# Pair loop rolled back into a hardware loop; causal mask of the row-maximum pass moved from TensorE into a fused VectorE instruction

A Trainium2 kernel in raw Bass, reviewed for correctness before it was run.

## The reference

~~~python
import numpy as np
import jax
import jax.numpy as jnp
def _softmax(x, axis=-1):
    return jax.nn.softmax(x, axis=axis)
def _gelu(x):
    return jax.nn.gelu(x, approximate=True)
def _silu(x):
    return jax.nn.silu(x)
def _sigmoid(x):
    return jax.nn.sigmoid(x)
def _layernorm(x, axis=-1, eps=1e-05):
    m = jnp.mean(x, axis=axis, keepdims=True)
    v = jnp.var(x, axis=axis, keepdims=True)
    return (x - m) / jnp.sqrt(v + eps)
def _scatter_add(tgt, idx, src, axis=0):
    return tgt.at[idx].add(src)
def _segment_sum(src, seg, n):
    return jax.ops.segment_sum(src, seg, n)
kernel_name = 'mk_seq_preln_d1_jaxref_r8_b6d8a0'
def setup_inputs(seed: int=0):
    np.random.seed(seed)
    _w = jnp.asarray
    def _L0_attn_setup():
        import math
        import jax, jax.numpy as jnp
        import numpy as np
        N_HEADS = 16
        ROPE_BASE = 10000.0
        def rotate_half(x):
            x_even = x[..., ::2]
            x_odd = x[..., 1::2]
            return jnp.stack((-x_odd, x_even), axis=-1).reshape(x.shape)
        def rope_cache(seq_len, head_dim, dtype):
            pos = jnp.arange(seq_len, dtype=jnp.float32)
            freqs = 1.0 / ROPE_BASE ** (jnp.arange(0, head_dim, 2, dtype=jnp.float32) / head_dim)
            angles = pos[:, None] * freqs[None, :]
            cos = jnp.repeat(jnp.cos(angles), 2, axis=-1).astype(dtype)
            sin = jnp.repeat(jnp.sin(angles), 2, axis=-1).astype(dtype)
            return (cos, sin)
        key = jax.random.key(seed)
        ks = jax.random.split(key, 5)
        B, S, D = (2, 256, 128)
        scale = 1.0 / math.sqrt(D)
        return {'x': jax.random.normal(ks[0], (B, S, D), dtype=jnp.float32), 'wq': jax.random.normal(ks[1], (D, D), dtype=jnp.float32) * scale, 'wk': jax.random.normal(ks[2], (D, D), dtype=jnp.float32) * scale, 'wv': jax.random.normal(ks[3], (D, D), dtype=jnp.float32) * scale, 'wo': jax.random.normal(ks[4], (D, D), dtype=jnp.float32) * scale}
    _L0_attn_in = _L0_attn_setup()
    def _L0_ffn_setup():
        import jax, jax.numpy as jnp
        import numpy as np
        DIM = 128
        DEPTH = 2
        HEADS = 8
        DIM_HEAD = 64
        WINDOW = 64
        INNER = HEADS * DIM_HEAD
        HID = int(DIM * 4 * 2 / 3)
        B, N = (2, 1024)
        QK_SCALE = 8.0
        def shift_token(t):
            t1, t2 = jnp.split(t, 2, axis=-1)
            t2 = jnp.pad(t2, ((0, 0), (1, 0), (0, 0)))[:, :-1]
            return jnp.concatenate([t1, t2], axis=-1)
        def l2norm(t):
            return t / jnp.clip(jnp.linalg.norm(t, axis=-1, keepdims=True), 1e-12)
        def rotate_half(x):
            x1, x2 = jnp.split(x, 2, axis=-1)
            return jnp.concatenate([-x2, x1], axis=-1)
        def rotary_xpos(q, k):
            n = q.shape[-2]
            half_idx = jnp.arange(0, DIM_HEAD, 2, dtype=jnp.float32)
            inv_freq = 1.0 / 10000.0 ** (half_idx / DIM_HEAD)
            t = jnp.arange(n, dtype=jnp.float32)
            freqs = t[:, None] * inv_freq[None, :]
            freqs = jnp.concatenate([freqs, freqs], axis=-1)
            base = (half_idx + 0.4 * DIM_HEAD) / (1.4 * DIM_HEAD)
            power = (t - n // 2) / float(WINDOW // 2)
            scale = base[None, :] ** power[:, None]
            scale = jnp.concatenate([scale, scale], axis=-1)
            cos, sin = (jnp.cos(freqs), jnp.sin(freqs))
            q = q * cos * scale + rotate_half(q) * sin * scale
            k = k * cos / scale + rotate_half(k) * sin / scale
            return (q, k)
        def local_attention(q, k, v):
            b, h, n, d = q.shape
            w = n // WINDOW
            bq = q.reshape(b, h, w, WINDOW, d) * QK_SCALE
            bk = k.reshape(b, h, w, WINDOW, d)
            bv = v.reshape(b, h, w, WINDOW, d)
            def look_around(t):
                p = jnp.pad(t, ((0, 0), (0, 0), (1, 0), (0, 0), (0, 0)))
                return jnp.concatenate([p[:, :, :w], p[:, :, 1:]], axis=3)
            bk, bv = (look_around(bk), look_around(bv))
            bt = jnp.arange(n).reshape(w, WINDOW)
            btp = jnp.pad(bt, ((1, 0), (0, 0)), constant_values=-1)
            btk = jnp.concatenate([btp[:w], btp[1:]], axis=1)
            sim = jnp.einsum('bhwid,bhwjd->bhwij', bq, bk)
            i = bt[:, :, None]
            j = btk[:, None, :]
            mask = (i < j) | (i > j + WINDOW) | (j == -1)
            sim = jnp.where(mask, -jnp.finfo(sim.dtype).max, sim)
            attn = jax.nn.softmax(sim, axis=-1)
            out = jnp.einsum('bhwij,bhwjd->bhwid', attn, bv)
            return out.reshape(b, h, n, d)
        def _layer(x, wqkv, qs, ksc, wo, lg, lb, w1, b1, w2, b2):
            b, n, _ = x.shape
            h = shift_token(x)
            qkv = h @ wqkv
            q, k, v = jnp.split(qkv, 3, axis=-1)
            to_heads = lambda t: t.reshape(b, n, HEADS, DIM_HEAD).transpose(0, 2, 1, 3)
            q, k, v = (to_heads(q), to_heads(k), to_heads(v))
            q = l2norm(q) * qs
            k = l2norm(k) * ksc
            q, k = rotary_xpos(q, k)
            o = local_attention(q, k, v)
            o = o.transpose(0, 2, 1, 3).reshape(b, n, INNER)
            x = x + o @ wo
            h = shift_token(x)
            mu = h.mean(-1, keepdims=True)
            var = h.var(-1, keepdims=True)
            h = (h - mu) / jnp.sqrt(var + 1e-05) * lg + lb
            h = h @ w1 + b1
            a, g = jnp.split(h, 2, axis=-1)
            h = a * jax.nn.gelu(g, approximate=False)
            x = x + h @ w2 + b2
            return x
        key = jax.random.key(seed)
        ks = jax.random.split(key, 6)
        return {'x': jax.random.normal(ks[0], (B, N, DIM), jnp.float32), 'wqkv': jax.random.normal(ks[1], (DEPTH, DIM, 3 * INNER), jnp.float32) * 0.02, 'q_scale': jnp.ones((DEPTH, DIM_HEAD), jnp.float32), 'k_scale': jnp.ones((DEPTH, DIM_HEAD), jnp.float32), 'wo': jax.random.normal(ks[2], (DEPTH, INNER, DIM), jnp.float32) * 0.02, 'ln_g': jnp.ones((DEPTH, DIM), jnp.float32), 'ln_b': jnp.zeros((DEPTH, DIM), jnp.float32), 'w1': jax.random.normal(ks[3], (DEPTH, DIM, 2 * HID), jnp.float32) * 0.02, 'b1': jnp.zeros((DEPTH, 2 * HID), jnp.float32), 'w2': jax.random.normal(ks[4], (DEPTH, HID, DIM), jnp.float32) * 0.02, 'b2': jnp.zeros((DEPTH, DIM), jnp.float32)}
    _L0_ffn_in = _L0_ffn_setup()
    _d = {'L0_attn_x': _L0_attn_in['x'], 'L0_attn_wq': _L0_attn_in['wq'], 'L0_attn_wk': _L0_attn_in['wk'], 'L0_attn_wv': _L0_attn_in['wv'], 'L0_attn_wo': _L0_attn_in['wo'], 'L0_ffn_wqkv': _L0_ffn_in['wqkv'], 'L0_ffn_q_scale': _L0_ffn_in['q_scale'], 'L0_ffn_k_scale': _L0_ffn_in['k_scale'], 'L0_ffn_wo': _L0_ffn_in['wo'], 'L0_ffn_ln_g': _L0_ffn_in['ln_g'], 'L0_ffn_ln_b': _L0_ffn_in['ln_b'], 'L0_ffn_w1': _L0_ffn_in['w1'], 'L0_ffn_b1': _L0_ffn_in['b1'], 'L0_ffn_w2': _L0_ffn_in['w2'], 'L0_ffn_b2': _L0_ffn_in['b2']}
    _x0 = _d['L0_attn_x']
    _d['L0_attn_x'] = jax.random.normal(jax.random.fold_in(jax.random.key(seed), 1), (16, 512, 128), dtype=_x0.dtype)
    del _x0
    return _d
def reference(L0_attn_x, L0_attn_wq, L0_attn_wk, L0_attn_wv, L0_attn_wo, L0_ffn_wqkv, L0_ffn_q_scale, L0_ffn_k_scale, L0_ffn_wo, L0_ffn_ln_g, L0_ffn_ln_b, L0_ffn_w1, L0_ffn_b1, L0_ffn_w2, L0_ffn_b2):
    def _L0_attn_ref(x, wq, wk, wv, wo):
        import math
        import jax, jax.numpy as jnp
        import numpy as np
        N_HEADS = 16
        ROPE_BASE = 10000.0
        def rotate_half(x):
            x_even = x[..., ::2]
            x_odd = x[..., 1::2]
            return jnp.stack((-x_odd, x_even), axis=-1).reshape(x.shape)
        def rope_cache(seq_len, head_dim, dtype):
            pos = jnp.arange(seq_len, dtype=jnp.float32)
            freqs = 1.0 / ROPE_BASE ** (jnp.arange(0, head_dim, 2, dtype=jnp.float32) / head_dim)
            angles = pos[:, None] * freqs[None, :]
            cos = jnp.repeat(jnp.cos(angles), 2, axis=-1).astype(dtype)
            sin = jnp.repeat(jnp.sin(angles), 2, axis=-1).astype(dtype)
            return (cos, sin)
        B, S, D = x.shape
        H = N_HEADS
        hd = D // H
        def split_heads(t):
            return t.reshape(B, S, H, hd).transpose(0, 2, 1, 3)
        q = split_heads(x @ wq.T)
        k = split_heads(x @ wk.T)
        v = split_heads(x @ wv.T)
        cos, sin = rope_cache(S, hd, x.dtype)
        cos = cos[None, None]
        sin = sin[None, None]
        q = q * cos + rotate_half(q) * sin
        k = k * cos + rotate_half(k) * sin
        scores = jnp.einsum('bhqd,bhkd->bhqk', q, k) / math.sqrt(hd)
        causal_mask = jnp.triu(jnp.ones((S, S), dtype=bool), k=1)
        scores = jnp.where(causal_mask, jnp.finfo(scores.dtype).min, scores)
        pattern = jax.nn.softmax(scores, axis=-1)
        head_out = jnp.einsum('bhqk,bhkd->bhqd', pattern, v)
        merged = head_out.transpose(0, 2, 1, 3).reshape(B, S, D)
        out = merged @ wo.T
        return out
    def _L0_ffn_ref(x, wqkv, q_scale, k_scale, wo, ln_g, ln_b, w1, b1, w2, b2):
        import jax, jax.numpy as jnp
        import numpy as np
        DIM = 128
        DEPTH = 2
        HEADS = 8
        DIM_HEAD = 64
        WINDOW = 64
        INNER = HEADS * DIM_HEAD
        HID = int(DIM * 4 * 2 / 3)
        B, N = (2, 1024)
        QK_SCALE = 8.0
        def shift_token(t):
            t1, t2 = jnp.split(t, 2, axis=-1)
            t2 = jnp.pad(t2, ((0, 0), (1, 0), (0, 0)))[:, :-1]
            return jnp.concatenate([t1, t2], axis=-1)
        def l2norm(t):
            return t / jnp.clip(jnp.linalg.norm(t, axis=-1, keepdims=True), 1e-12)
        def rotate_half(x):
            x1, x2 = jnp.split(x, 2, axis=-1)
            return jnp.concatenate([-x2, x1], axis=-1)
        def rotary_xpos(q, k):
            n = q.shape[-2]
            half_idx = jnp.arange(0, DIM_HEAD, 2, dtype=jnp.float32)
            inv_freq = 1.0 / 10000.0 ** (half_idx / DIM_HEAD)
            t = jnp.arange(n, dtype=jnp.float32)
            freqs = t[:, None] * inv_freq[None, :]
            freqs = jnp.concatenate([freqs, freqs], axis=-1)
            base = (half_idx + 0.4 * DIM_HEAD) / (1.4 * DIM_HEAD)
            power = (t - n // 2) / float(WINDOW // 2)
            scale = base[None, :] ** power[:, None]
            scale = jnp.concatenate([scale, scale], axis=-1)
            cos, sin = (jnp.cos(freqs), jnp.sin(freqs))
            q = q * cos * scale + rotate_half(q) * sin * scale
            k = k * cos / scale + rotate_half(k) * sin / scale
            return (q, k)
        def local_attention(q, k, v):
            b, h, n, d = q.shape
            w = n // WINDOW
            bq = q.reshape(b, h, w, WINDOW, d) * QK_SCALE
            bk = k.reshape(b, h, w, WINDOW, d)
            bv = v.reshape(b, h, w, WINDOW, d)
            def look_around(t):
                p = jnp.pad(t, ((0, 0), (0, 0), (1, 0), (0, 0), (0, 0)))
                return jnp.concatenate([p[:, :, :w], p[:, :, 1:]], axis=3)
            bk, bv = (look_around(bk), look_around(bv))
            bt = jnp.arange(n).reshape(w, WINDOW)
            btp = jnp.pad(bt, ((1, 0), (0, 0)), constant_values=-1)
            btk = jnp.concatenate([btp[:w], btp[1:]], axis=1)
            sim = jnp.einsum('bhwid,bhwjd->bhwij', bq, bk)
            i = bt[:, :, None]
            j = btk[:, None, :]
            mask = (i < j) | (i > j + WINDOW) | (j == -1)
            sim = jnp.where(mask, -jnp.finfo(sim.dtype).max, sim)
            attn = jax.nn.softmax(sim, axis=-1)
            out = jnp.einsum('bhwij,bhwjd->bhwid', attn, bv)
            return out.reshape(b, h, n, d)
        def _layer(x, wqkv, qs, ksc, wo, lg, lb, w1, b1, w2, b2):
            b, n, _ = x.shape
            h = shift_token(x)
            qkv = h @ wqkv
            q, k, v = jnp.split(qkv, 3, axis=-1)
            to_heads = lambda t: t.reshape(b, n, HEADS, DIM_HEAD).transpose(0, 2, 1, 3)
            q, k, v = (to_heads(q), to_heads(k), to_heads(v))
            q = l2norm(q) * qs
            k = l2norm(k) * ksc
            q, k = rotary_xpos(q, k)
            o = local_attention(q, k, v)
            o = o.transpose(0, 2, 1, 3).reshape(b, n, INNER)
            x = x + o @ wo
            h = shift_token(x)
            mu = h.mean(-1, keepdims=True)
            var = h.var(-1, keepdims=True)
            h = (h - mu) / jnp.sqrt(var + 1e-05) * lg + lb
            h = h @ w1 + b1
            a, g = jnp.split(h, 2, axis=-1)
            h = a * jax.nn.gelu(g, approximate=False)
            x = x + h @ w2 + b2
            return x
        for l in range(DEPTH):
            x = _layer(x, wqkv[l], q_scale[l], k_scale[l], wo[l], ln_g[l], ln_b[l], w1[l], b1[l], w2[l], b2[l])
        return x
    x = L0_attn_x
    x = x + _L0_attn_ref(_layernorm(x, axis=-1), L0_attn_wq, L0_attn_wk, L0_attn_wv, L0_attn_wo)
    x = x + _L0_ffn_ref(_layernorm(x, axis=-1), L0_ffn_wqkv, L0_ffn_q_scale, L0_ffn_k_scale, L0_ffn_wo, L0_ffn_ln_g, L0_ffn_ln_b, L0_ffn_w1, L0_ffn_b1, L0_ffn_w2, L0_ffn_b2)
    return x
_drawn_inputs = setup_inputs
def setup_inputs(seed=0):
    import zlib
    import numpy as np
    out = dict(_drawn_inputs(seed))
    spreads = {'L0_ffn_q_scale': (1.0, 0.6),
     'L0_ffn_k_scale': (1.0, 0.6),
     'L0_ffn_ln_g': (1.0, 0.6),
     'L0_ffn_ln_b': (0.0, 0.8),
     'L0_ffn_b1': (0.0, 0.8),
     'L0_ffn_b2': (0.0, 0.468)}
    factors = {'L0_ffn_wqkv': 3.363, 'L0_ffn_wo': 3.37, 'L0_ffn_w1': 6.216, 'L0_ffn_w2': 6.121}
    for name, (base, spread) in spreads.items():
        noise = np.random.default_rng([zlib.crc32(name.encode()), seed]).standard_normal(out[name].shape)
        drawn = base * np.exp(spread * noise) if base else spread * noise
        out[name] = jnp.asarray(drawn.astype(out[name].dtype))
    for name, factor in factors.items():
        out[name] = (out[name] * factor).astype(out[name].dtype)
    return out
~~~

## The kernel before

This version passed the check below.

Parts that the change does not touch are left out, as marked.

~~~python
from contextlib import ExitStack
import numpy as np
import concourse.bass as bass
from concourse import mybir
ALU = mybir.AluOpType
ACT = mybir.ActivationFunctionType
AX = mybir.AxisListType
F32 = mybir.dt.float32
BF16 = mybir.dt.bfloat16
P = 128
B, S, D = 16, 512, 128
NT = S // P
LANES = 2
PAIRS = B // LANES
EPS = 1e-5
H1, E1 = 16, 8
VW = E1 + 1
SPLIT = 3
QK_ROWS = SPLIT * SPLIT * E1
ROWS = QK_ROWS + SPLIT
SEG = {0: (0, 512), 1: (512, 384), 2: (1024, 256), 3: (896, 128)}
CHUNKS = ((0,), (1, 3), (2,))
UNIT = 4
UNITS = LANES * H1 // UNIT
RING = 4
BEHIND = UNIT + 2
PARTS1 = len(CHUNKS)
STEPS = H1 * LANES // 16
AHEAD = 44
SCORES = 1280
SCALE1 = float(1.0 / np.sqrt(E1))
L = 2
H2, E2, WIN = 8, 64, 64
INNER = H2 * E2
PAIR2 = H2 // 2
BLK = P // WIN
WINS = BLK * PAIR2
HALVES = 2
HT = NT // HALVES
HS = HT * P
LAYER_LANES = L * LANES
ITEMS = LAYER_LANES * NT
PIECES = LAYER_LANES * HALVES
VO = E2 + 1
HID = int(D * 4 * 2 / 3)
CH = [(0, 128), (128, 128), (256, HID - 256)]
TAIL = CH[2][1]
NEG = -3.0e38
# ... lines 49 to 53 left out
class Signal:
    def __init__(self, nc, ctx, name, n=1):
        self.sem = [ctx.enter_context(nc.semaphore(f"{name}_{z}")) for z in range(LANES)]
# ... lines 57 to 59 left out
class Count:
    def __init__(self, nc, ctx, name, n):
        self.sem = ctx.enter_context(nc.semaphore(name))
# ... lines 63 to 65 left out
class Landed:
    def __init__(self, nc, ctx, name, n=1):
        self.sem = ctx.enter_context(nc.semaphore(name))
        self.n = n
    def at(self, i, k):
        return i * (16 * self.n) + 16 * k
    def now(self, i):
        return i * (16 * self.n) + 16 * self.n
def later(i, by):
    return i + by if isinstance(i, int) else Later(i, by)
def lives(i, by):
    return not isinstance(i, int) or 0 <= i + by < PAIRS
def place(m):
    m %= ITEMS
    return m // (NT * LANES), m // NT % LANES, m % NT
def half_of(p):
    p %= PIECES
    return p // (HALVES * LANES), p // HALVES % LANES, p % HALVES
def tile_in(i, m):
    return lives(i, m // ITEMS)
def piece_in(i, p):
    return lives(i, p // PIECES)
def head_in(i, h):
    return lives(i, h // (H1 * LANES))
def unit_in(i, u):
    return lives(i, u // UNITS)
def step_at(s, pos):
    return STEPS * s + pos // PARTS1 + AHEAD, pos % PARTS1
def bodies(eng, emit):
    emit(-2, range(ITEMS))
    emit(-1, range(ITEMS))
    emit(0, range(ITEMS))
    for i in range(1, PAIRS):
        emit(i, range(ITEMS))
    emit(PAIRS, range(4))
def build(nc, t, out):
    with ExitStack() as ctx:
        def sb(name, shape, dt=F32):
            return ctx.enter_context(nc.sbuf_tensor(name, shape, dt))
        def signal(name, n=1):
            return Signal(nc, ctx, name, n)
        def count(name, n):
            return Count(nc, ctx, name, n)
        def landed(name, n=1):
            return [Landed(nc, ctx, f"{name}{z}", n) for z in range(LANES)]
        ident = sb("ident", [P, P])
        identb = sb("identb", [P, P], BF16)
        causal = sb("causal", [P, P], BF16)
        causal_t = sb("causal_t", [P, P], BF16)
        band = sb("band", [P, 2, P], BF16)
        cos1 = sb("cos1", [P, S])
        sin1 = sb("sin1", [P, S])
        w1st = sb("w1st", [P, 6, P])
        rot = sb("rot", [P, L, NT, 2, 2, E2])
        scl = sb("scl", [P, L, 2, E2])
        wqkv = sb("wqkv", [P, L, 3 * INNER])
        wo2 = sb("wo2", [P, L, PAIR2, D])
        w1 = sb("w1", [P, L, 2 * HID])
        w2 = sb("w2", [P, L, 3, D])
        b1 = sb("b1", [P, L, 2, 3])
        lgb = sb("lgb", [P, L, 2])
        nhalf = sb("nhalf", [P, 2 * H2])
        spare = sb("spare", [P, 1])
        unit1 = sb("unit1", [P, 1])
        pool_spare = sb("pool_spare", [P, 1])
        X1 = sb("X1", [P, NT, D])
        XR = [sb(f"XR{h}", [P, HT, D]) for h in range(HALVES)]
        Z_first = [sb(f"Z_first{z}", [P, NT, D]) for z in range(LANES)]
        Z = [sb(f"Z{z}", [P, NT, D]) for z in range(LANES)]
        XN = [sb(f"XN{n}", [P, HT, D]) for n in range(2)]
        ZT = [sb(f"ZT{z}", [P, S]) for z in range(LANES)]
        stats = [sb(f"stats{z}", [P, NT, 12]) for z in range(LANES)]
        mv = [sb(f"mv{z}", [P, NT, 2]) for z in range(LANES)]
        veps = [sb(f"veps{z}", [P, NT]) for z in range(LANES)]
        rstd = [sb(f"rstd{z}", [P, NT]) for z in range(LANES)]
        stats1 = sb("first_stats", [P, NT, 6])
        mv1 = sb("first_mv", [P, NT, 2])
        veps1 = sb("first_veps", [P, NT])
# ... lines 144 to 153 left out
        qkp = sb("qkp", [P, 2, SPLIT, S], BF16)
        V1 = [sb(f"V1{z}", [P, NT, H1 * VW + 32 - VW]) for z in range(LANES)]
        QA = [sb(f"QA{n}", [P, UNIT, S], BF16) for n in range(RING)]
        KA = [sb(f"KA{n}", [P, UNIT, S], BF16) for n in range(RING)]
        nmax = sb("nmax", [P, NT, H1])
        nres = sb("nres", [P, NT, H1])
        nparts = sb("nparts", [P, NT, P], BF16)
        NMT = sb("NMT", [P, S], BF16)
        PT1 = sb("PT1", [P, UNIT, SCORES])
        U = sb("U", [P, S])
        rec1 = sb("rec1", [P, NT, UNIT])
        MG = sb("MG", [P, NT, P])
        XT = sb("XT", [P, S])
        RAW = [sb(f"RAW{n}", [P, 2 * INNER])[:, :] for n in range(2)]
        SQ = sb("SQ", [P, 2 * INNER])[:, :]
        RC = sb("RC", [P, 2 * INNER])[:, :]
        RS = sb("RS", [P, 2 * INNER])[:, :]
        QN = sb("QN", [P, 2 * INNER])[:, :]
        PX = sb("PX", [P, H2 * P])[:, :]
        PT = sb("PT", [P, 2, PAIR2, P])[:, :, :, :]
        ON = sb("ON", [P, INNER])[:, :]
        OT = sb("OT", [P, INNER])[:, :]
        QT = sb("QT", [P, PAIR2, P])[:, :, :]
        KT = sb("KT", [P, PAIR2, 2 * P])[:, :, :]
        V_odd = sb("V_odd", [P, H2, VO])
        V_even = [sb(f"V_even{n}", [P, H2, VO]) for n in range(2)]
        G = sb("G", [P, 3, HS])
# ... lines 181 to 185 left out
        ps = ctx.enter_context(nc.psum_tensor("ps", [P, 8, 512], F32))
# ... lines 187 to 189 left out
        q_ps, k_ps, m_ps, a_ps = ps[:, 0, :], ps[:, 1, :], ps[:, 4, :], ps[:, 7, :]
        def for_max(i, x):
            return ps[:, 3 if isinstance(i, int) and i < 0 and x % 2 else 5, :]
        def for_exp(i, x):
# ... lines 194 to 196 left out
        parts_dram = [nc.dram_tensor(f"parts{z}", (2, SPLIT * E1, H1 * S), BF16, kind="Internal").ap()
                      for z in range(LANES)]
        x1_dram = nc.dram_tensor("x1_kept", (B, S, D), F32, kind="Internal").ap()
        first_consts = ctx.enter_context(nc.semaphore("first_consts"))
        consts = ctx.enter_context(nc.semaphore("consts"))
        made = ctx.enter_context(nc.semaphore("made"))
        tables = ctx.enter_context(nc.semaphore("tables"))
# ... lines 204 to 300 left out
        N_FIRST, N_CONST = 4, 10 + L * 7
        N_MADE = LANES + 9
# ... lines 303 to 306 left out
        def _(sp):
# ... lines 308 to 312 left out
            for dst, src in ((ident[:, :], t["ident"]), (w1st[:, :, :], t["w1st"]), (cos1[:, :], t["cos1"]),
                             (sin1[:, :], t["sin1"])):
                sp.dma_start(dst, src).then_inc(first_consts, 16)
            for e in range(RING):
                sp.dma_start(KA[e][QK_ROWS:ROWS, :, :], t["ones"]).then_inc(ones_in[e].sem, 16)
            for dst, src in (
                (identb[:, :], t["identb"]), (causal[:, :], t["causal"]),
# ... lines 320 to 325 left out
            ):
                sp.dma_start(dst, src).then_inc(consts, 16)
            for l in range(L):
                for c, (c0, w) in enumerate(CH):
                    sp.dma_start(w2[0:w, l, c, :], t["w2"][l, c0:c0 + w, :]).then_inc(consts, 16)
                sp.dma_start(w2[TAIL:TAIL + 1, l, 2, :], t["b2"][l:l + 1, :]).then_inc(consts, 16)
                sp.dma_start(rot[:, l, :, :, :, :], t["rot"]).then_inc(consts, 16)
# ... lines 333 to 336 left out
            def body(i, slots):
# ... lines 338 to 358 left out
                def lay_out(u):
                    z, h0, e = u % UNITS // (UNITS // LANES), u * UNIT % H1, u % RING
                    cols = slice(h0 * S, (h0 + UNIT) * S)
                    for w in range(2):
                        if h0 == 0:
                            sp.wait_ge(*past(stored[w][z].sem, stored[w][z].now(later(i, u // UNITS))))
                        for a in range(SPLIT):
# ... lines 366 to 370 left out
                            else:
                                src = parts_dram[z][1][:, cols]
                                dst = KA[e][r0:r0 + SPLIT * E1, :, :]
                            sp.dma_start(dst, src).then_inc(laid[e].sem, 16)
                def move_values(m):
                    sp.wait_ge(*past(v_ready.sem, v_ready.at(i, m + 1)))
                    for n, rows in enumerate((slice(0, WIN), slice(WIN, P))):
                        sp.dma_start(V_even[(m + n) % 2][rows, :, :], V_odd[rows, :, :]).then_inc(v_moved.sem, 16)
                def shift_tokens(m):
                    l, z, tt = place(m)
                    dst = XN[m // HT % 2][:, m % HT, D // 2:D]
                    sp.wait_ge(*past(z_acc.sem, z_acc.at(i, m + 1)))
                    sp.dma_start(dst[1:P, :], Z[z][0:P - 1, tt, D // 2:D]).then_inc(shifted.sem, 16)
                    first = Z[z][P - 1:P, tt - 1, D // 2:D] if tt else ident[0:1, D // 2:D]
                    sp.dma_start(dst[0:1, :], first).then_inc(shifted.sem, 16)
                def lay_maxima(u):
                    h0, e = u * UNIT % H1, u % RING
                    sp.wait_ge(*past(nmt_ready.sem, nmt_ready.at(i, u + 1)))
                    for a in range(SPLIT):
                        sp.dma_start(QA[e][QK_ROWS + a:QK_ROWS + a + 1, :, :],
                                     NMT[a * H1 + h0:a * H1 + h0 + UNIT, :]).then_inc(nm_laid[e].sem, 16)
                for s in slots:
                    if s == 1 and lives(i, -1):
# ... lines 394 to 433 left out
            for h in range(HALVES):
                sp.wait_ge(y_out[h].sem, 16 * LANES * PAIRS)
        @block.tensor
        def _(pe):
            pe.wait_ge(first_consts, 16 * N_FIRST)
            pe.wait_ge(made, N_MADE)
            def turn(dst, src, n=NT):
                for tt in range(n):
                    last = pe.transpose(dst[:, tt * P:(tt + 1) * P], src(tt), ident[:, :])
                return last
            def next_turn(n, z):
                pe.wait_ge(*past(next_ln.sem[z], next_ln.at(n, 1)))
                turn(a_ps, lambda tt: XN_next[:, tt, :]).then_inc(next_tr.sem[z], 1)
            def next_project(n, z, g):
                if g:
                    pe.wait_ge(*past(roped.sem[z], roped.at(n, g)))
                else:
                    pe.wait_ge(*past(next_xt.sem[z], next_xt.at(n, 1)))
                pe.matmul(a_ps, w1st[:, g, :], XT_next[:, :], start=True, stop=True).then_inc(proj.sem[z], 1)
            def next_values(n, z):
                pe.wait_ge(*past(roped.sem[z], roped.at(n, 4)))
                for tt in range(NT):
                    mm = pe.matmul(a_ps[:, tt * P:(tt + 1) * P], XT_next[:, tt * P:(tt + 1) * P],
                                   w1st[:, 4, :], start=True, stop=True)
                mm.then_inc(v1_done.sem[z], 1)
            def body(i, slots):
                def scores_max(h, c):
                    x, e = PARTS1 * h + c, h // UNIT % RING
                    if c == 0 and h % UNIT == 0:
                        pe.wait_ge(*past(laid[e].sem, laid[e].at(i, 2 * SPLIT * (h // UNIT // RING + 1))))
                    pe.wait_ge(*past(maxed.sem, maxed.at(i, before_in_bank(i, x))))
                    dst, base = for_max(i, x), SEG[CHUNKS[c][0]][0]
                    for r in CHUNKS[c]:
                        qt = NT - 1 - r
                        c0, w = SEG[r][0] - base, SEG[r][1]
                        pe.matmul(dst[:, c0:c0 + w], QA[e][0:QK_ROWS, h % UNIT, qt * P:(qt + 1) * P],
                                  KA[e][0:QK_ROWS, h % UNIT, 0:w], start=True, stop=False)
                        last = pe.matmul(dst[:, c0 + w - P:c0 + w], identb[:, :], causal[:, :],
                                         start=False, stop=True)
                    last.then_inc(scored.sem, 1)
                def scores_exp(h, c):
                    x, e = PARTS1 * h + c, h // UNIT % RING
                    if c == 0 and h % UNIT == 0:
                        pe.wait_ge(*past(nm_laid[e].sem, nm_laid[e].at(i, SPLIT * (h // UNIT // RING + 1))))
                    pe.wait_ge(*past(exped.sem, exped.at(i, before_in_bank(i, x))))
                    dst, base = for_exp(i, x), SEG[CHUNKS[c][0]][0]
                    for kt in CHUNKS[c]:
                        c0, w = SEG[kt][0] - base, SEG[kt][1]
                        pe.matmul(dst[:, c0:c0 + w], KA[e][0:ROWS, h % UNIT, kt * P:(kt + 1) * P],
                                  QA[e][0:ROWS, h % UNIT, kt * P:S], start=True, stop=False)
                        last = pe.matmul(dst[:, c0:c0 + P], identb[:, :], causal_t[:, :],
                                         start=False, stop=True)
                    last.then_inc(scored_t.sem, 1)
                def turn_maxima(s, u):
                    pe.wait_ge(*past(nm_parts.sem, nm_parts.at(i, u + 1)))
                    z, two = s // 8, later(i, 2)
                    if s == 0 and lives(i, 0):
                        pe.wait_ge(*past(zt_ready.sem[1], zt_ready.at(i, 1)))
                    elif s % 8 == 2 and lives(i, 2):
                        pe.wait_ge(*past(next_xt.sem[z], next_xt.at(two, 1)))
                    elif s % 8 == 4 and lives(i, 2):
                        pe.wait_ge(*past(roped.sem[z], roped.at(two, 3)))
                    elif s % 8 == 6 and lives(i, 2):
                        pe.wait_ge(*past(v1_ready.sem[z], v1_ready.at(two, 1)))
                    else:
                        pe.wait_ge(*past(mg_ready.sem, mg_ready.at(i, u - 1)))
                    tp = a_ps[:, 0:S // 2].bitcast(BF16)
                    for tt in range(NT):
                        last = pe.transpose(tp[:, tt * P:(tt + 1) * P], nparts[:, tt, :], identb[:, :])
                    last.then_inc(nm_tr.sem, 1)
                def values(s, u):
                    z, h0, k = u % UNITS // (UNITS // LANES), u * UNIT % H1, s // 8
                    pe.wait_ge(*past(v1_ready.sem[z], v1_ready.at(later(i, u // UNITS), 1)))
                    if s % 8 == 3 and lives(i, 2):
# ... lines 508 to 518 left out
                    for kt in range(NT):
                        c0, w = SEG[kt]
                        for n in range(UNIT):
                            h = h0 + n
                            last = pe.matmul(a_ps[32 * n:32 * (n + 1), kt * P:S], V1[z][:, kt, h * VW:h * VW + 32],
                                             PT1[:, n, c0:c0 + w], start=(kt == 0), stop=(kt == NT - 1))
                    last.then_inc(pv_done.sem, 1)
                def heads_out(u):
                    pe.wait_ge(*past(u_ready.sem, u_ready.at(i, u + 1)))
# ... lines 528 to 546 left out
                def merged_project(z):
                    pe.wait_ge(*past(xt_ready.sem[z], xt_ready.at(later(i, 1), 1)))
                    for tt in range(NT):
                        last = pe.matmul(a_ps[:, tt * P:(tt + 1) * P], XT[:, tt * P:(tt + 1) * P],
                                         w1st[:, 5, :], start=True, stop=True)
                    last.then_inc(wo_done.sem[z], 1)
                def first_turn(z):
                    pe.wait_ge(*past(ln_out.sem[z], ln_out.at(later(i, 1), 1)))
# ... lines 555 to 561 left out
                def project_qk(m):
# ... lines 563 to 567 left out
                    for w in range(2):
                        mm = pe.matmul(ps[:, w, :], ZT[z][:, tt * P:(tt + 1) * P],
                                       wqkv[:, l, w * INNER:(w + 1) * INNER], start=True, stop=True)
                    mm.then_inc(qk_mm.sem, 1)
                def turn_qk(m):
# ... lines 573 to 576 left out
                def project_v(m):
                    l, z, tt = place(m)
                    pe.wait_ge(*past(qt_ready.sem, qt_ready.at(i, m + 1)))
                    pe.matmul(q_ps, ZT[z][:, tt * P:(tt + 1) * P], wqkv[:, l, 2 * INNER:3 * INNER],
                              start=True, stop=True).then_inc(v_mm.sem, 1)
                def scores(m):
                    l, z, tt = place(m)
# ... lines 584 to 765 left out
        def _(v):
            v.wait_ge(first_consts, 16 * N_FIRST)
            v.wait_ge(made, N_MADE)
            def moments(k, z, src, to, counted, meant, done):
                stats, mv, veps = to
                for tt in range(NT):
                    ins = v.bn_stats(stats[:, tt, :], src[:, tt, :])
                ins.then_inc(counted.sem[z], 1)
                v.wait_ge(*past(counted.sem[z], counted.at(k, 1)))
                v.tensor_copy(spare[:, 0:1], nhalf[:, 0:1])
                for tt in range(NT):
                    ins = v.bn_aggr(mv[:, tt, :], stats[:, tt, :])
                ins.then_inc(meant.sem[z], 1)
                v.wait_ge(*past(meant.sem[z], meant.at(k, 1)))
                v.tensor_scalar(veps[:, :], mv[:, :, 1], EPS, None, ALU.add).then_inc(done.sem[z], 1)
            def next_moments(n, z):
                v.wait_ge(*past(x_next_in[z].sem, x_next_in[z].now(n)))
# ... lines 783 to 787 left out
                v.tensor_tensor(rope_t[:, :], a_ps, cos1[:, :], ALU.mult).then_inc(roped.sem[z], 1)
            def next_sin(n, z, w):
                if w:
                    v.wait_ge(*past(parts.sem[z], parts.at(n, w)))
                v.wait_ge(*past(proj.sem[z], proj.at(n, 2 * w + 2)))
                v.tensor_tensor(rope_s[:, :], a_ps, sin1[:, :], ALU.mult).then_inc(roped.sem[z], 1)
                v.wait_ge(*past(roped.sem[z], roped.at(n, 2 * w + 2)))
                v.tensor_tensor(rope_t[:, :], rope_t[:, :], rope_s[:, :], ALU.add).then_inc(rope_sum.sem[z], 1)
            def next_rest(n, z, w):
                v.wait_ge(*past(part_hi.sem[z], part_hi.at(n, w + 1)))
                v.tensor_tensor(rope_s[:, :], rope_t[:, :], qkp[:, w, 0, :], ALU.subtract).then_inc(part_res.sem[z], 1)
            def next_low(n, z, w):
                v.wait_ge(*past(part_mid.sem[z], part_mid.at(n, w + 1)))
                v.tensor_tensor(qkp[:, w, 2, :], rope_s[:, :], qkp[:, w, 1, :],
                                ALU.subtract).then_inc(parts.sem[z], 1)
            def scale_tables():
                v.wait_ge(consts, 16 * N_CONST)
                for l in range(L):
                    for tt in range(NT):
                        m = v.tensor_tensor(rot[:, l, tt, :, :, :], rot[:, l, tt, :, :, :],
                                            scl[:, l, :, :].unsqueeze(1).to_broadcast([P, 2, 2, E2]), ALU.mult)
                m.then_inc(tables, 1)
            half = D // 2
            def body(i, slots):
                def row_maxima(h, c):
                    x = PARTS1 * h + c
                    v.wait_ge(*past(scored.sem, scored.at(i, x + 1)))
                    base = SEG[CHUNKS[c][0]][0]
                    for r in CHUNKS[c]:
                        c0, w = SEG[r][0] - base, SEG[r][1]
                        ins = v.tensor_reduce(nmax[:, NT - 1 - r, h % H1:h % H1 + 1], for_max(i, x)[:, c0:c0 + w],
                                              AX.X, ALU.max, negate=True)
                    ins.then_inc(maxed.sem, 1)
                def heads_over_sum(u):
                    h0 = u * UNIT % H1
                    v.wait_ge(*past(u_tr.sem, u_tr.at(i, u + 1)))
                    heads = a_ps.rearrange("p (t c e) -> p t c e", t=NT, c=UNIT)
                    v.reciprocal(rec1[:, :, :], heads[:, :, :, E1]).then_inc(rec1_ready.sem, 1)
                    v.wait_ge(*past(rec1_ready.sem, rec1_ready.at(i, u + 1)))
                    dst = MG[:, :, h0 * E1:(h0 + UNIT) * E1].rearrange("p t (c e) -> p t c e", c=UNIT)
                    v.tensor_tensor(dst, heads[:, :, :, 0:E1],
                                    rec1[:, :, :].unsqueeze(3).to_broadcast([P, NT, UNIT, E1]),
                                    ALU.mult).then_inc(mg_ready.sem, 1)
                def attention_step(s, pos):
                    h, c = step_at(s, pos)
                    if head_in(i, h):
                        row_maxima(h, c)
                def add_attention(k, z):
                    flat = X1[:, :, :].rearrange("p t d -> p (t d)")
                    v.wait_ge(*past(x_in[z].sem, x_in[z].now(k)))
                    v.wait_ge(*past(wo_done.sem[z], wo_done.at(k, 1)))
                    v.tensor_tensor(flat, a_ps, flat, ALU.add).then_inc(x1_ready.sem[z], 1)
                    v.wait_ge(*past(x1_ready.sem[z], x1_ready.at(k, 1)))
                    moments(k, z, X1, (stats1, mv1, veps1), ln_stats, ln_mean, ln_var)
                def unit_heads(m):
                    v.wait_ge(*past(added.sem, added.at(i, m + 1)))
                    v.wait_ge(*past(inv_ready.sem, inv_ready.at(i, m + 1)))
                    v.wait_ge(*past(k_tr.sem, k_tr.at(i, m)))
                    v.tensor_tensor(QN.rearrange("p (h e) -> p h e", e=E2), RC.rearrange("p (h e) -> p h e", e=E2),
                                    inv[:, :].unsqueeze(2).to_broadcast([P, 2 * H2, E2]),
                                    ALU.mult).then_inc(qn_ready.sem, 1)
                def maxima(m):
                    blocks = sc_ps.rearrange("p (h c) -> p h c", h=H2)
                    v.wait_ge(*past(s_mm.sem, s_mm.at(i, m + 1)))
                    v.tensor_reduce(nm[:, :], blocks, AX.X, ALU.max, negate=True).then_inc(max_ready.sem, 1)
                    v.wait_ge(*past(max_ready.sem, max_ready.at(i, m + 1)))
                    v.wait_ge(*past(p_tr.sem, p_tr.at(i, m)))
                    v.tensor_tensor(PX.rearrange("p (h c) -> p h c", h=H2), blocks,
                                    nm[:, :].unsqueeze(2).to_broadcast([P, H2, P]),
                                    ALU.add).then_inc(sub_ready.sem, 1)
                def norms(m):
                    v.wait_ge(*past(sq_done.sem, sq_done.at(i, m + 1)))
                    v.wait_ge(*past(inv_ready.sem, inv_ready.at(i, m)))
                    v.tensor_reduce(ss[:, :], SQ.rearrange("p (h e) -> p h e", e=E2), AX.X,
                                    ALU.add).then_inc(ss_sum.sem, 1)
                    v.wait_ge(*past(ss_sum.sem, ss_sum.at(i, m + 1)))
                    v.tensor_scalar(ss[:, :], ss[:, :], 1e-24, None, ALU.max).then_inc(ss_ready.sem, 1)
                def over_sums(m):
                    v.wait_ge(*past(o_mm.sem, o_mm.at(i, m + 1)))
# ... lines 867 to 872 left out
                def add_heads(m):
# ... lines 874 to 876 left out
                    v.wait_ge(*past(wo_mm.sem, wo_mm.at(i, m + 1)))
                    v.tensor_tensor(Z[z][:, tt, :], m_ps[:, 0:D], src[:, tt, :], ALU.add).then_inc(z_acc.sem, 1)
                def tokens(m):
                    l, z, tt = place(m)
# ... lines 881 to 886 left out
                def tile_moments(m):
# ... lines 888 to 892 left out
                    v.tensor_scalar(veps[z][:, tt:tt + 1], mv[z][:, tt, 1:2], EPS, None,
                                    ALU.add).then_inc(tile_var.sem, 1)
                def gate_up(p, c):
                    l, z, h = half_of(p)
# ... lines 897 to 901 left out
                    v.scalar_tensor_tensor(out=G[0:w, c, :], in0=m_ps[0:w, n * HS:(n + 1) * HS],
                                           scalar=b1[0:w, l, 0, c:c + 1], in1=G[0:w, c, :],
                                           op0=ALU.add, op1=ALU.mult).then_inc(hid.sem, 1)
                def add_mlp(p):
                    l, z, h = half_of(p)
                    v.wait_ge(*past(down_mm.sem, down_mm.at(i, p + 1)))
                    zh = Z[z][:, h * HT:(h + 1) * HT, :]
                    v.tensor_tensor(zh, m_ps[:, 0:HS].rearrange("p (t d) -> p t d", t=HT), zh,
                                    ALU.add).then_inc(z_out.sem, 1)
                    if l == L - 1:
                        v.wait_ge(*past(x1_back[h].sem, x1_back[h].at(later(i, p // PIECES), z + 1)))
                        v.wait_ge(*past(z_out.sem, z_out.at(i, p + 1)))
                        v.tensor_tensor(XR[h][:, :, :], XR[h][:, :, :], zh, ALU.add).then_inc(fin.sem[h], 1)
                for s in slots:
                    z, one, two = s // 8, later(i, 1), later(i, 2)
# ... lines 917 to 973 left out
        def _(a):
# ... lines 975 to 985 left out
            def next_v_over(n, z):
                a.wait_ge(*past(v1_done.sem[z], v1_done.at(n, 1)))
                a.copy(V1[z][:, :, 0:H1 * VW].rearrange("p t (h e) -> p t h e", h=H1)[:, :, :, 0:E1],
                       a_ps.rearrange("p (t h e) -> p t h e", t=NT, h=H1)).then_inc(v1_ready.sem[z], 1)
            def body(i, slots):
                def maxima_over(u):
# ... lines 992 to 1012 left out
                def merged_over(k, z):
                    a.wait_ge(*past(mg_tr.sem[z], mg_tr.at(k, 1)))
                    a.copy(XT[:, :], a_ps).then_inc(xt_ready.sem[z], 1)
                def turned_over(z, src, c0, n):
                    a.copy(ZT[z][0:64, c0:c0 + n], src[0:64, 0:n])
                    n = min(n, S - 1 - c0)
                    a.copy(ZT[z][64:128, c0 + 1:c0 + 1 + n], src[64:128, 0:n]).then_inc(zt_ready.sem[z], 1)
                def first_over(k, z):
                    a.wait_ge(*past(z_first.sem[z], z_first.at(k, 1)))
# ... lines 1022 to 1124 left out
        def _(g):
# ... lines 1126 to 1135 left out
            g.wait_ge(made, N_MADE)
            def normalise(dst, src, mv, rstd):
                g.tensor_tensor(pool_spare[:, :], nhalf[:, 0:1], nhalf[:, 0:1], ALU.mult)
                for tt in range(NT):
# ... lines 1140 to 1153 left out
            def body(i, slots):
                def maxima_parts(u):
                    h0 = u * UNIT % H1
                    hs = slice(h0, h0 + UNIT)
                    units = unit1[:, :].unsqueeze(2).to_broadcast([P, NT, UNIT])
                    part = lambda a: nparts[:, :, a * H1 + h0:a * H1 + h0 + UNIT]
                    g.wait_ge(*past(maxed.sem, maxed.at(i, PARTS1 * UNIT * (u + 1))))
                    g.wait_ge(*past(nm_tr.sem, nm_tr.at(i, u)))
                    g.tensor_tensor(part(0), nmax[:, :, hs], units, ALU.mult).then_inc(nm_high.sem, 1)
                    g.wait_ge(*past(nm_high.sem, nm_high.at(i, u + 1)))
                    g.tensor_tensor(nres[:, :, hs], nmax[:, :, hs], part(0), ALU.subtract).then_inc(nm_rest.sem, 1)
                    g.wait_ge(*past(nm_rest.sem, nm_rest.at(i, u + 1)))
                    g.tensor_tensor(part(1), nres[:, :, hs], units, ALU.mult).then_inc(nm_mid.sem, 1)
# ... lines 1167 to 1181 left out
                def rotate_by_sin(m):
# ... lines 1183 to 1187 left out
                    for w in range(2):
                        ins = g.tensor_tensor(turned[:, w, :, :, :], by_half[:, w, :, :, :],
                                              table[:, w, :, :].unsqueeze(1).to_broadcast([P, H2, 2, E2 // 2]),
                                              ALU.mult)
                    ins.then_inc(rs_ready.sem, 1)
                    g.wait_ge(*past(rc_ready.sem, rc_ready.at(i, m + 1)))
                    g.wait_ge(*past(rs_ready.sem, rs_ready.at(i, m + 1)))
                    g.tensor_tensor(RC, RC, RS, ALU.add).then_inc(added.sem, 1)
                def over_norms(m):
                    g.wait_ge(*past(ss_ready.sem, ss_ready.at(i, m + 1)))
                    g.wait_ge(*past(qn_ready.sem, qn_ready.at(i, m)))
                    g.tensor_tensor(inv[:, :], ss[:, :], nhalf[:, :], ALU.pow).then_inc(inv_ready.sem, 1)
                def tile_normalise(m):
# ... lines 1201 to 1204 left out
                    xn = XN[m // HT % 2][:, m % HT, :]
                    for c0, src in ((0, Z[z][:, tt, :]), (half, xn)):
                        ins = g.tensor_scalar(xn[:, c0:c0 + half], src[:, c0:c0 + half],
                                              mv[z][:, tt, 0:1], rstd[z][:, tt:tt + 1],
                                              ALU.subtract, ALU.mult)
                    ins.then_inc(ln_ready.sem, 1)
                for s in slots:
                    if isinstance(i, int) and i == -2 and s == 8:
                        g.wait_ge(consts, 16 * N_CONST)
                        g.wait_ge(tables, 1)
                    if s % 2 == 0 and unit_in(i, s // 2 + 10):
                        maxima_parts(s // 2 + 10)
                    if s % 8 == 1 and lives(i, 2):
                        next_normalise(later(i, 2), s // 8)
                    if s == 15 and lives(i, 1):
                        first_normalise(later(i, 1), 1)
                    if tile_in(i, s + 2):
                        over_norms(s + 2)
                        rotate_by_cos(s + 2)
                    if tile_in(i, s + 2):
                        rotate_by_sin(s + 2)
                    if tile_in(i, s - 1):
                        tile_root(s - 1)
                    if tile_in(i, s - 1):
                        tile_normalise(s - 1)
                    if s == 7 and lives(i, 1):
                        first_normalise(later(i, 1), 0)
            bodies(g, body)
def constants():
    f = np.float32
    bf = mybir.dt.np(BF16)
    q, k = np.arange(P)[:, None], np.arange(P)[None, :]
    i = q % WIN
    seen, own = (k >= i) & (k <= i + WIN), k >= WIN
    rows = [np.where(q < WIN, np.roll(x, WIN, axis=1), x) for x in (seen, np.where(q < WIN, seen & own, seen))]
    const = {
        "ident": np.eye(P, dtype=f), "identb": np.eye(P, dtype=bf),
        "causal": np.where(k > q, f(NEG), f(0)).astype(bf), "causal_t": np.where(q > k, f(NEG), f(0)).astype(bf),
        "band": np.where(np.stack(rows, 1), f(0), f(NEG)).astype(bf),
        "one_row": np.ones((1, HS), f),
        "ones": np.ones((SPLIT, UNIT * S), bf),
    }
    freqs = (f(1.0) / f(10000.0) ** (np.arange(0, E1, 2, dtype=f) / f(E1))).astype(f)
    angle = np.arange(S, dtype=f)[:, None] * freqs[None, :]
    e = np.arange(P) // H1
    const["cos1"] = np.cos(angle).astype(f)[:, e // 2].T
    const["sin1"] = (np.sin(angle).astype(f)[:, e // 2] * np.where(e % 2, f(1), f(-1))).T
    half = np.arange(0, E2, 2, dtype=f)
    tok = np.arange(S, dtype=f)
    angle = tok[:, None] * (f(1.0) / f(10000.0) ** (half / f(E2)))[None, :]
    angle = np.concatenate([angle, angle], -1)
    base = (half + f(0.4 * E2)) / f(1.4 * E2)
    scale = base[None, :] ** ((tok - S // 2) / f(WIN // 2))[:, None]
    scale = np.concatenate([scale, scale], -1)
    sign = np.where(np.arange(E2) < E2 // 2, f(1), f(-1))
    cos, sin = np.cos(angle), np.sin(angle) * sign
    rot = np.stack([[cos * scale * f(8), cos / scale], [sin * scale * f(8), sin / scale]])
    const["rot"] = rot.reshape(2, 2, NT, P, E2).transpose(3, 2, 0, 1, 4)
    return {n: np.ascontiguousarray(v, v.dtype if v.dtype == bf else f) for n, v in const.items()}
def kernel(**inputs):
    import concourse.bacc as bacc
    from concourse.bass_utils import run_bass_kernel_spmd as run
    a = {n.replace("L0_attn_", "a_").replace("L0_ffn_", "f_"): np.asarray(v) for n, v in inputs.items()}
    turned = np.arange(E1) ^ 1
    def by_width(w, order):
        return w.reshape(H1, E1, D)[:, order].transpose(2, 1, 0).reshape(D, D)
    same = np.arange(E1)
    swapped = np.roll(np.arange(E2), E2 // 2)
    b1 = np.zeros((P, L, 2, 3), a["f_b1"].dtype)
    for c, (c0, w) in enumerate(CH):
        for s in range(2):
            b1[0:w, :, s, c] = a["f_b1"][:, s * HID + c0:s * HID + c0 + w].T
    arrays = {
        "x": np.concatenate([a["a_x"], a["a_x"][:LANES]]),
        "w1st": np.stack([by_width(a["a_wq"], same), by_width(a["a_wq"], turned), by_width(a["a_wk"], same),
                          by_width(a["a_wk"], turned), a["a_wv"].T, a["a_wo"].T], axis=1),
# ... lines 1281 to 1285 left out
    arrays = {f"in_{n}": np.ascontiguousarray(v) for n, v in arrays.items()}
    nc = bacc.Bacc("TRN2", target_bir_lowering=False, num_devices=1)
    t = {n[3:]: nc.dram_tensor(n, v.shape, mybir.dt.from_np(v.dtype), kind="ExternalInput").ap()
         for n, v in arrays.items()}
    out = nc.dram_tensor("out", (B, S, D), F32, kind="ExternalOutput").ap()
# ... lines 1291 to 1293 left out
~~~

## The change

The steady-state pairs are emitted once inside `eng.Fori(1, PAIRS - 2)`, with the last two pairs and the tail still emitted statically, so each engine's program is much shorter. The row-maximum pass drops its mask matmul on TensorE. VectorE instead adds a causal mask `[P, S]` to the raw scores, scales by -1 and reduces with min in one `tensor_tensor_reduce`, which leaves the negated row maximum in `nmax` as before. The elementwise result goes to a scratch tile, `masked`, that nothing reads.

~~~diff
--- before.py
+++ after.py
@@ -94,10 +94,12 @@
 def bodies(eng, emit):
     emit(-2, range(ITEMS))
     emit(-1, range(ITEMS))
     emit(0, range(ITEMS))
-    for i in range(1, PAIRS):
+    with eng.Fori(1, PAIRS - 2) as i:
         emit(i, range(ITEMS))
+    emit(PAIRS - 2, range(ITEMS))
+    emit(PAIRS - 1, range(ITEMS))
     emit(PAIRS, range(4))
 def build(nc, t, out):
     with ExitStack() as ctx:
         def sb(name, shape, dt=F32):
@@ -109,9 +111,10 @@
         def landed(name, n=1):
             return [Landed(nc, ctx, f"{name}{z}", n) for z in range(LANES)]
         ident = sb("ident", [P, P])
         identb = sb("identb", [P, P], BF16)
-        causal = sb("causal", [P, P], BF16)
+        causal = sb("causal", [P, S], BF16)
+        masked = sb("masked", [P, S], BF16)
         causal_t = sb("causal_t", [P, P], BF16)
         band = sb("band", [P, 2, P], BF16)
         cos1 = sb("cos1", [P, S])
         sin1 = sb("sin1", [P, S])
@@ -465,12 +468,10 @@
                     dst, base = for_max(i, x), SEG[CHUNKS[c][0]][0]
                     for r in CHUNKS[c]:
                         qt = NT - 1 - r
                         c0, w = SEG[r][0] - base, SEG[r][1]
-                        pe.matmul(dst[:, c0:c0 + w], QA[e][0:QK_ROWS, h % UNIT, qt * P:(qt + 1) * P],
-                                  KA[e][0:QK_ROWS, h % UNIT, 0:w], start=True, stop=False)
-                        last = pe.matmul(dst[:, c0 + w - P:c0 + w], identb[:, :], causal[:, :],
-                                         start=False, stop=True)
+                        last = pe.matmul(dst[:, c0:c0 + w], QA[e][0:QK_ROWS, h % UNIT, qt * P:(qt + 1) * P],
+                                         KA[e][0:QK_ROWS, h % UNIT, 0:w], start=True, stop=True)
                     last.then_inc(scored.sem, 1)
                 def scores_exp(h, c):
                     x, e = PARTS1 * h + c, h // UNIT % RING
                     if c == 0 and h % UNIT == 0:
@@ -814,10 +815,11 @@
                     v.wait_ge(*past(scored.sem, scored.at(i, x + 1)))
                     base = SEG[CHUNKS[c][0]][0]
                     for r in CHUNKS[c]:
                         c0, w = SEG[r][0] - base, SEG[r][1]
-                        ins = v.tensor_reduce(nmax[:, NT - 1 - r, h % H1:h % H1 + 1], for_max(i, x)[:, c0:c0 + w],
-                                              AX.X, ALU.max, negate=True)
+                        ins = v.tensor_tensor_reduce(masked[:, 0:w], for_max(i, x)[:, c0:c0 + w],
+                                                     causal[:, S - w:S], -1.0, -NEG, ALU.add, ALU.min,
+                                                     nmax[:, NT - 1 - r, h % H1:h % H1 + 1])
                     ins.then_inc(maxed.sem, 1)
                 def heads_over_sum(u):
                     h0 = u * UNIT % H1
                     v.wait_ge(*past(u_tr.sem, u_tr.at(i, u + 1)))
@@ -1238,9 +1240,9 @@
     seen, own = (k >= i) & (k <= i + WIN), k >= WIN
     rows = [np.where(q < WIN, np.roll(x, WIN, axis=1), x) for x in (seen, np.where(q < WIN, seen & own, seen))]
     const = {
         "ident": np.eye(P, dtype=f), "identb": np.eye(P, dtype=bf),
-        "causal": np.where(k > q, f(NEG), f(0)).astype(bf), "causal_t": np.where(q > k, f(NEG), f(0)).astype(bf),
+        "causal": np.concatenate([np.zeros((P, S - P)), np.where(k > q, f(NEG), f(0))], 1).astype(bf), "causal_t": np.where(q > k, f(NEG), f(0)).astype(bf),
         "band": np.where(np.stack(rows, 1), f(0), f(NEG)).astype(bf),
         "one_row": np.ones((1, HS), f),
         "ones": np.ones((SPLIT, UNIT * S), bf),
     }
~~~

## The check

The check is the build for the chip, then a run in the instruction-level simulator with its race detector on. The run must end, and the outputs must be finite and agree with the reference within bounds. The ways it can end:

A. it passes
B. a data race: two accesses to the same memory (SBUF, PSUM or DRAM) that nothing orders, a PSUM bank conflict among them
C. a semaphore race: a wait that different increments can meet, or an increment or clear that is not ordered with a wait and can change what the wait sees
D. deadlock or hang: instructions wait on each other for ever, whether the build finds the cycle, the simulator stops, or the run times out
E. NaN or inf turns up in an output or on the way
F. wrong values: finite, but they differ from the reference by more than the check allows
G. a read of memory that was never written or still holds another tile's data, or an access out of bounds
H. the build refuses the kernel: no space, an operand or instruction that the hardware rules do not allow, or a check of the builder such as low-precision accumulation
I. the chip stops the program with an error

## The review, before the run

**Loop trips.** `PAIRS` is 8. With an exclusive end the loop covers pairs 1 to 5, and the static emits cover 6, 7 and the tail. Inside the loop `lives` answers True for every offset, which is right in every trip only for offsets within -1..2.
- Heads: `h` is at most 2·15+1+44 = 75, and 75//32 = 2.
- Units: `s // 2 + 10` is at most 17, and 17//8 = 2.
- Tiles: `s - 1` gives -1 and `s + 2` gives at most 1.

For i = 1..5 all of these fall in 0..7, so none of these guards is wrongly true.

Ring choices (`u % RING`, `(m + n) % 2`, `m // HT % 2`) depend only on the position inside the pair, and 8 units and 16 tiles are whole numbers of turns. `for_max` uses bank 5 alone for any i ≥ 0, static or not. `later` already builds a `Later` object for a non-integer i, and waits take their values from `at(i, k)`. Counts therefore match the unrolled form. The hidden DRAM indexing for a register i cannot be read here.

**Mask content.** `causal` is now 384 zero columns followed by the 128-wide triangle. The slice `causal[:, S - w:S]` for w = 512, 384, 256, 128 puts the triangle on the last 128 keys, which is the old `dst[:, c0 + w - P:c0 + w]`. The host array and the SBUF tile are both `[128, 512]` bf16 and it is still one DMA, so `N_CONST` stays right.

**Ordering of `causal`.** VectorE is a new reader. First use is i = -2, s = 10 (h = 64). The old `scores_max` read `causal` and `identb` on TensorE, so TensorE was already ordered after that load. That ordering is untouched, and `scored` passes it on through `v.wait_ge(*past(scored.sem, scored.at(i, x + 1)))`. Safe.

**PSUM.** Each segment is now one matmul with `start=True, stop=True`. Segments 1 and 3 share a bank at columns 0..383 and 384..511. The second start clears bits, not data, and nothing accumulates afterwards. TensorE still waits on `maxed` before reuse, and `scored` and `maxed` still rise once per chunk. Every column VectorE reads was just written.

**Numerics.** Under the reading scale·(in0 + in1), reduced with min from 3e38, the result is -max(s + mask). The bf16 form of -3e38 is finite, because bf16 has the fp32 exponent range, so `masked` holds no inf. Every row has its diagonal key. The same `nmax` is split into three bf16 parts and used for numerator and denominator, so even a coarse maximum cancels. `scores_exp` keeps its own `causal_t` mask.

**Operands.** One input is PSUM fp32 and the other is SBUF bf16, which respects the limit of one PSUM tensor input from the Trainium skill's PSUM page. The accumulator target is fp32 `[P, 1]`. Only the discarded elementwise output is bf16, and the reduction is min, not a sum. The positional order scale, scalar, op0, op1 is taken on trust.

**Space.** The change adds 768 + 1024 bytes per partition. The visible tiles sum to roughly 190 KiB, and the skill's SBUF page gives about 208 KiB usable. A few hidden tiles remain, but a shortfall of under 2 KiB is unlikely.

**Least trusted place: `masked`.** In chunk `(1, 3)` two consecutive VectorE instructions write `masked[:, 0:384]` and `masked[:, 0:128]` with no semaphore between them. Elsewhere this kernel orders even same-engine reuse, for example the `parts` wait before `rope_s` is rewritten. Nobody reads `masked`, and both writes come from one in-order queue. Only a detector that rejects same-engine write-after-write would object. Across chunks for i ≥ 0, `maxed` to TensorE to `scored` already orders the writes. `nmax` columns remain distinct per head and query tile, and their hand-over to GpSimd through `maxed` is unchanged.

Chances: A 66%, B 14%, C 2%, D 3%, E 2%, F 4%, G 1%, H 7%, I 1%.

Forecast: A

## The result

The version failed with a data race.

~~~text
RaceCondition: Single-core race (core 0)
WRITE(masked) without proper synchronization with prior op WRITE(masked) which is DVE instruction #39, but this WRITE is only synchronized with DVE instructions through #38.
Prior Instruction I-10939 : DVE TENSOR_TENSOR_REDUCE_ADD_MIN wait:S[scored]>=1 out=[dt.bfloat16@masked_set:[[512, 128], [1, 512]], dt.float32@nmax_set+48:[[64, 128], [1, 1]]] in=[dt.float32@ps_set+2560:[[4096, 128], [1, 512]], dt.bfloat16@causal_set:[[512, 128], [1, 512]], 300000000000000000000000000000000000000, -1] isa_opcode=174 verify=True op_name=TENSOR_TENSOR_REDUCE_ADD_MIN rd1_en=True subdim=0 shape=CustomDveShape.TTSS imm2=0.0 row=1 perf_max=0 stateful=False 
Current Instruction I-10941 : DVE TENSOR_TENSOR_REDUCE_ADD_MIN wait:S[scored]>=2 out=[dt.bfloat16@masked_set:[[512, 128], [1, 384]], dt.float32@nmax_set+32:[[64, 128], [1, 1]]] in=[dt.float32@ps_set+1536:[[4096, 128], [1, 384]], dt.bfloat16@causal_set+128:[[512, 128], [1, 384]], 300000000000000000000000000000000000000, -1] isa_opcode=174 verify=True op_name=TENSOR_TENSOR_REDUCE_ADD_MIN rd1_en=True subdim=0 shape=CustomDveShape.TTSS imm2=0.0 row=1 perf_max=0 stateful=False 
~~~

## The repair

A later version passed the same check. Against the failing version:

~~~diff
--- before.py
+++ after.py
@@ -89,37 +89,34 @@
     return lives(i, h // (H1 * LANES))
 def unit_in(i, u):
     return lives(i, u // UNITS)
 def step_at(s, pos):
     return STEPS * s + pos // PARTS1 + AHEAD, pos % PARTS1
 def bodies(eng, emit):
     emit(-2, range(ITEMS))
     emit(-1, range(ITEMS))
     emit(0, range(ITEMS))
-    with eng.Fori(1, PAIRS - 2) as i:
+    for i in range(1, PAIRS):
         emit(i, range(ITEMS))
-    emit(PAIRS - 2, range(ITEMS))
-    emit(PAIRS - 1, range(ITEMS))
     emit(PAIRS, range(4))
 def build(nc, t, out):
     with ExitStack() as ctx:
         def sb(name, shape, dt=F32):
             return ctx.enter_context(nc.sbuf_tensor(name, shape, dt))
         def signal(name, n=1):
             return Signal(nc, ctx, name, n)
         def count(name, n):
             return Count(nc, ctx, name, n)
         def landed(name, n=1):
             return [Landed(nc, ctx, f"{name}{z}", n) for z in range(LANES)]
         ident = sb("ident", [P, P])
         identb = sb("identb", [P, P], BF16)
         causal = sb("causal", [P, S], BF16)
-        masked = sb("masked", [P, S], BF16)
         causal_t = sb("causal_t", [P, P], BF16)
         band = sb("band", [P, 2, P], BF16)
         cos1 = sb("cos1", [P, S])
         sin1 = sb("sin1", [P, S])
         w1st = sb("w1st", [P, 6, P])
         rot = sb("rot", [P, L, NT, 2, 2, E2])
         scl = sb("scl", [P, L, 2, E2])
         wqkv = sb("wqkv", [P, L, 3 * INNER])
         wo2 = sb("wo2", [P, L, PAIR2, D])
@@ -810,19 +807,19 @@
                 m.then_inc(tables, 1)
             half = D // 2
             def body(i, slots):
                 def row_maxima(h, c):
                     x = PARTS1 * h + c
                     v.wait_ge(*past(scored.sem, scored.at(i, x + 1)))
                     base = SEG[CHUNKS[c][0]][0]
                     for r in CHUNKS[c]:
                         c0, w = SEG[r][0] - base, SEG[r][1]
-                        ins = v.tensor_tensor_reduce(masked[:, 0:w], for_max(i, x)[:, c0:c0 + w],
+                        ins = v.tensor_tensor_reduce(for_max(i, x)[:, c0:c0 + w], for_max(i, x)[:, c0:c0 + w],
                                                      causal[:, S - w:S], -1.0, -NEG, ALU.add, ALU.min,
                                                      nmax[:, NT - 1 - r, h % H1:h % H1 + 1])
                     ins.then_inc(maxed.sem, 1)
                 def heads_over_sum(u):
                     h0 = u * UNIT % H1
                     v.wait_ge(*past(u_tr.sem, u_tr.at(i, u + 1)))
                     heads = a_ps.rearrange("p (t c e) -> p t c e", t=NT, c=UNIT)
                     v.reciprocal(rec1[:, :, :], heads[:, :, :, E1]).then_inc(rec1_ready.sem, 1)
                     v.wait_ge(*past(rec1_ready.sem, rec1_ready.at(i, u + 1)))
~~~

## Which parts matter

Each of these was run through the same check:

- only the part of the repair at lines 98 to 101 (from `with eng.Fori(1, PAIRS - 2) as i:`) of the failing version: failed with a data race, as before
- only the part of the repair at lines 819 to 819 (from `ins = v.tensor_tensor_reduce(masked[:, 0:w], for_max(i, x)[:, c0:c0 + `) of the failing version: passed the check

## Why

**The fault.** The change gave the row-maximum instruction a scratch output that every call shares. `masked[:, 0:w]` always starts at column 0, so any two calls of `row_maxima` overlap in `masked`. The change adds no wait that orders one such write after the previous one.

The old `tensor_reduce` wrote only `nmax[:, NT - 1 - r, h % H1:h % H1 + 1]`, a different column for each head and query tile. Consecutive calls shared no output, so VectorE needed no wait on itself.

**The reported pair.** `step_at` gives `h = 2·s + pos // 3 + 44`. In `emit(-2, ...)`, `head_in` first holds at h = 64, which is s = 10. There `x = PARTS1 * h + c` is 192 for c = 0 and 193 for c = 1. With 96 chunks per pair these are the first two chunks of pair 0, which agrees with the tool's `S[scored]>=1` and `S[scored]>=2`.

The operands agree too.
- The prior write has `nmax_set+48`, which is query tile 3 with head column 0 and width 512. That is chunk `(0,)`.
- The current write has `nmax_set+32`, which is query tile 2 and width 384. That is the first segment of chunk `(1, 3)`.

The pair therefore crosses from one chunk to the next.

**Why `scored` does not order them.** For negative i, `return ps[:, 3 if isinstance(i, int) and i < 0 and x % 2 else 5, :]` alternates banks. The tool shows this: `ps_set+2560` is bank 5 and `ps_set+1536` is bank 3, at 512 columns per bank.

TensorE's wait, `maxed.at(i, before_in_bank(i, x))`, concerns, judging by the name `before_in_bank`, the chunk that last used the same bank. The body of `before_in_bank` is left out, but the message shows the consequence. When `scored` reaches 2, VectorE knows its own work only through instruction 38, and the first write to `masked` is number 39.

**A second pair.** Inside chunk `(1, 3)` the two segments also write `masked` from column 0, with no wait between them in any pair. The run stopped before reaching that one, so no message confirms it.

**The repair.** Line 819 decides. Run alone it passed, with `Fori` and the unused `masked` tile still in place. It makes the output the instruction's own input, `for_max(i, x)[:, c0:c0 + w]`.
- Segments 1 and 3 now write columns 0 to 383 and 384 to 511, which do not overlap.
- Consecutive chunks for negative i write different banks.
- VectorE writes the same columns of a bank again only after TensorE has waited on `maxed` and raised `scored`, and that chain already guarded the bank.
- The output is fp32, which the PSUM write rule asks for. The next `start=True` matmul overwrites what is left there.

This cures the fault rather than hiding it, because the unordered shared destination is gone.

**Unrelated lines.** Replacing `Fori` by the Python loop, run alone, failed with a data race as before. Dropping the `masked` allocation is tidying after line 819.

**Not settled.** Keeping `masked` and adding a wait on VectorE's own completion before each write should also satisfy the checker (not run). The runs do not show whether the pair inside chunk `(1, 3)` would be reported on its own.

## On a chip

Probably only the checker objects. By the code, `masked` is introduced by this change and no line reads it, so whichever write lands last changes no result, and the `nmax` columns of the two instructions are distinct. No chip run is shown.

## The review in hindsight

The review picked out `masked` as the least trusted place and described the missing order, yet gave letter B 14% and forecast A.

The sentence "Only a detector that rejects same-engine write-after-write would object" is consistent with the result. What went wrong is the weight given to it: the forecast assumed without support that the detector treats one in-order queue as order. The review had just cited the opposite practice, the `parts` wait before `rope_s` is rewritten. `norms` shows it as well: VectorE waits on its own `ss_sum` before reading and rewriting `ss`. The skill's VectorE page also says that the pipeline drain is no data-visibility fence on the same engine.

The cross-chunk argument was also cut short: "Across chunks for i ≥ 0, `maxed` to TensorE to `scored` already orders the writes." The case of negative i was left open, although the review itself had placed the first use at i = -2, s = 10. The printed `for_max` alternates banks 3 and 5 there, so consecutive chunks need not be chained through `maxed`. That was the pair reported.

The clearing of the loop, mask slices, counts and the types of the inputs and the accumulator was borne out by the line-819 run, which passed with all of them in place; that run replaced the bf16 elementwise output.

## What to carry to other kernels

When an instruction gains an output, even one that is thrown away, treat that output as a buffer: find the previous write to the same bytes and the wait that shows it finished. In this check, two writes from one engine's in-order queue still raced when no semaphore had carried the first one's completion back. Check the prologue trips apart from the steady state, since alternating banks can remove an ordering chain that a single bank provides. Writing the throwaway result over the instruction's own input can place it under guards that already exist; check first that nothing reads that input afterwards, that those guards order the new write as well as the old read, and that the memory accepts the output's dtype.
